# A change to a kernel

A Trainium2 kernel in raw Bass. Each change is traced through the code before it is run; then its result is given, and at the end why.

## The kernel

This version passes the check below. Parts that the changes do not touch are left out, as marked.

~~~python
from contextlib import ExitStack
import concourse.bass as bass
from concourse import mybir
F32 = mybir.dt.float32
F32R = mybir.dt.float32r
F16 = mybir.dt.float16
I32 = mybir.dt.int32
ALU = mybir.AluOpType
ACT = mybir.ActivationFunctionType
AX = mybir.AxisListType
ds = bass.ds
P = 128
EPS = 1e-5
def build_program(nc, a, out):
    N, C = a["x"].shape
    (E,) = a["src"].shape
    HID = a["W_rel"].shape[1]
# ... lines 18 to 21 left out
    WN = 125
    NW = N // WN
# ... lines 24 to 29 stand in the diff
    NG = NW // GW
# ... lines 31 to 33 left out
    KT = HID // P
    CT = C // P
    GATES = (0, 2, 3)
    MT = 3 * KT
# ... lines 38 to 43 left out
    RP = N // P
    LR = 4
# ... lines 46 to 48 left out
    with ExitStack() as ctx:
        def sb(name, shape, dt=F32):
            return ctx.enter_context(nc.sbuf_tensor(name, shape, dt))
        def sem(name):
            return ctx.enter_context(nc.semaphore(name))
# ... lines 54 to 61 left out
        wih_h = sb("wih_h", [P, KT, MT, P], F32R)
        wih_l = sb("wih_l", [P, KT, MT, P], F32R)
# ... lines 64 to 67 left out
        wxs_h = sb("wxs_h", [P, CT, HG], F32R)
# ... lines 69 to 75 stand in the diff
        hl_l = sb("hl_l", [P, KT, 2 * P], F32R)
        at_h = sb("at_h", [P, CT, 2 * P], F32R)
# ... lines 78 to 82 left out
        xin = sb("xin", [P, 2, C])
        x2 = sb("x2", [P, 2, C])
        x2_h = sb("x2_h", [P, 2, C], F32R)
# ... lines 86 to 92 stand in the diff
        norm = sb("norm", [P, HG])
        swt = sb("swt", [P, 2, KT, WN])
        biasx = sb("biasx", [P, HG])
        ident = sb("ident", [P, P])
# ... lines 97 to 101 left out
        didx = sb("didx", [P, 2, CH], I32)
        ones = sb("ones", [P, 1])
# ... lines 104 to 111 stand in the diff
        stats = sb("stats", [P, 2, LR, 6])
# ... lines 113 to 122 left out
        col = sb("col", [P, 8])
        coli = sb("coli", [P, 1], I32)
# ... lines 125 to 133 left out
        pick = scratch[:, 8400:8400 + NW + 2]
        hot_words = oneh[:, :, :, :].rearrange("p a b c -> p (a b c)").bitcast(F32)
# ... lines 136 to 143 stand in the diff
        bxb = swt[:, :, :, :].rearrange("p a b c -> p (a b c)")[:, 256:256 + KT * P].rearrange(
# ... lines 145 to 155 left out
        bfx, tokens, tokt, qt, kt, vv, att, attt, tmp = (carve(G, HG) for _ in range(9))
# ... lines 157 to 164 stand in the diff
        v_h, v_l = (w[:, FB * 1024:(FB + 1) * 1024].rearrange("p (j c) -> p j c", c=C) for w in (wih_hf, wih_lf))
        ps = ctx.enter_context(nc.psum_tensor("ps", [P, 8, 512], F32))
        SUM_A, SUM_B, XA, XX, HA, HB, TOK = 0, 1, 2, 3, 4, 5, 6
# ... lines 168 to 171 left out
        ld_small, ld_w1, ld_wih, ld_wx, ld_wfc = (sem(n) for n in ("ld_small", "ld_w1", "ld_wih", "ld_wx", "ld_wfc"))
        ld_rows = sem("ld_rows")
        ln_in = [sem(f"ln_in{k}") for k in range(3)]
# ... lines 175 to 182 stand in the diff
        w1_free, wprep_t, wprep_h, wprep_l, wxt_t, wxt_c, wxs_m, wxs_c, w_ready = (
            sem(n) for n in ("w1_free", "wprep_t", "wprep_h", "wprep_l", "wxt_t", "wxt_c", "wxs_m", "wxs_c", "w_ready"))
# ... lines 185 to 188 left out
        gen_rows = [sem(f"gen_rows{k}") for k in range(3)]
# ... lines 190 to 196 stand in the diff
        gen_in = sem("gen_in")
# ... lines 198 to 203 stand in the diff
            sem(n) for n in ("y_mm", "x2_step", "var_done", "sd_done", "rstd_done", "res_done", "res_st"))
# ... lines 205 to 208 left out
        swt_mm, swt_done, swt_st, tok_mm = sem("swt_mm"), sem("swt_done"), sem("swt_st"), sem("tok_mm")
# ... lines 210 to 234 left out
        def three(eng, dst, wh, wl, xh, xl, first, last):
            eng.matmul(dst, wh, xh, start=first, stop=False)
            eng.matmul(dst, wh, xl, start=False, stop=False)
            return eng.matmul(dst, wl, xh, start=False, stop=last)
        @block.sync
        def _(sp):
# ... lines 241 to 250 left out
            def store_chunk(k):
                sp.wait_ge(ln_hi, k + 1)
                sp.wait_ge(ln_lo[k % 2], k // 2 + 1)
                if k < NCH:
                    dst = table[0:RP * P, :].rearrange("(p r) c -> p r c", p=P)[:, k * LR:(k + 1) * LR, :]
# ... lines 256 to 259 left out
            load_chunk(1)
# ... lines 261 to 270 stand in the diff
            sp.dma_start(bsl, a["b_slice"].partition_broadcast(P)).then_inc(ld_small, 16)
# ... lines 272 to 277 stand in the diff
                sp.dma_start(t[E:EP].rearrange("(p b) -> p b", p=P), idx[:, 0, :]).then_inc(ld_pads, 16)
# ... lines 279 to 300 left out
            with sp.If(general):
# ... lines 302 to 309 left out
                sp.wait_ge(gen_st, 16 * NW + 16)
# ... lines 311 to 318 stand in the diff
            def turn(t, gather, gnn, ffn, ahead):
                if gather:
# ... lines 321 to 335 left out
                if gnn:
# ... lines 337 to 339 left out
                    for u, v in PARTS:
                        sp.dma_start(xin[u:v, :, :], pair_rows(a["x"], p, C)[u:v]).then_inc(x_in, 16)
                if ahead:
                    edges(t + 1, 1)
# ... lines 344 to 354 stand in the diff
            sp.wait_ge(wprep_t, MT)
            sp.dma_start(raw[:, 0:KT * C].rearrange("p (k n) -> p k n", n=C),
# ... lines 357 to 369 left out
            def f_load(n, k):
# ... lines 371 to 375 left out
                if not (isinstance(n, int) and n == 0):
# ... lines 377 to 383 stand in the diff
# ... lines 384 to 391 left out
        def after(eng, s, n):
            if not (isinstance(n, int) and n <= 0):
                eng.wait_ge(s, n)
        def valid(x):
            return x.rearrange("p k (e n) -> p (k e) n", n=P)[:, :, 0:WN]
# ... lines 397 to 402 stand in the diff
# ... lines 403 to 408 left out
        def _(pool):
# ... lines 410 to 416 left out
            pool.memset(ones[:, :], 1.0).then_inc(consts, 1)
            pool.memset(eps[:, :], EPS).then_inc(consts, 1)
            pool.iota(sidx[:, 0, :], [[0, CH]], base=0, channel_multiplier=0).then_inc(pads_set, 1)
            pool.iota(didx[:, 0, :], [[0, CH]], base=NOWHERE, channel_multiplier=0).then_inc(pads_set, 1)
# ... lines 421 to 433 stand in the diff
# ... lines 434 to 436 left out
            pool.wait_ge(plan_done, 2)
            general = pool.value_load(flag_i[0:1, 0:1], min_val=0, max_val=1)
            def gather(e, j, done):
                pool.indirect_dma_start(ring[:, e, j, :], None, table,
                                        bass.IndirectOffsetOnAxis(ap=sidx[:, e, j:j + 1], axis=0)).then_inc(done, 16)
# ... lines 442 to 451 left out
            def gathers(p):
                for e in range(2):
                    for k, used in enumerate((half_used[e], sum_done[e])):
                        if k == 0:
# ... lines 456 to 463 stand in the diff
# ... lines 464 to 475 left out
        def _(act):
# ... lines 477 to 521 left out
            def norm_x2(p):
                act.wait_ge(rstd_done, 2 * p + 2)
                act.wait_ge(res_done, p + 1)
                for e in range(2):
                    act.activation(x2[0:WN, e, :], x2[0:WN, e, :], ACT.Identity,
                                   bias=nmr[0:WN, 0, e:e + 1], scale=rstd[0:WN, 0, e:e + 1]).then_inc(x2_norm, 1)
                act.wait_ge(x2_norm, 2 * p + 2)
                after(act, tok_mm, p)
# ... lines 530 to 536 stand in the diff
                                   bias=brel[:, m:m + 1]).then_inc(h_act, 1)
                act.wait_ge(h_act, KT * p + 2 * q + 2)
                act.activation(h_h[:, 2 * q:2 * q + 2, :], hf[:, 2 * q:2 * q + 2, :], ACT.Copy).then_inc(h_hi, 1)
# ... lines 540 to 565 stand in the diff
                    relu_h(t - 1, 0)
                if ffn:
                    dev_x2(t - 2)
                if gnn:
# ... lines 570 to 607 stand in the diff
# ... lines 608 to 626 left out
        def _(pe):
            pe.wait_ge(consts, NCONST)
            pe.wait_ge(w_ready, 4)
# ... lines 630 to 645 stand in the diff
                    pe.wait_ge(pe_step, 1)
                for ct in range(CT):
# ... lines 648 to 651 left out
# ... lines 652 to 659 stand in the diff
# ... lines 660 to 679 left out
            for n in range(MT):
# ... lines 681 to 687 left out
                for k in range(KT):
                    last = pe.transpose(ps[:, XA + n % 2, k * P:(k + 1) * P], raw[:, s * HID + k * P:s * HID + (k + 1) * P],
                                        ident[:, :])
                last.then_inc(wprep_t, 1)
# ... lines 692 to 701 stand in the diff
# ... lines 702 to 705 left out
                for e in range(2):
# ... lines 707 to 710 left out
                    for hh in range(CT):
                        last = pe.transpose(ps[:, XA, hh * 256 + e * P:hh * 256 + e * P + WN],
                                            agg[0:WN, e, hh * P:(hh + 1) * P], ident[0:WN, 0:WN])
                last.then_inc(xt_done, 1)
# ... lines 715 to 721 stand in the diff
                        xh, xl = ((at_h, at_l), (xt_h, xt_l))[k // CT]
# ... lines 723 to 726 left out
            def transpose_x2(p):
                pe.wait_ge(x2_norm, 2 * p + 2)
                for e in range(2):
                    for hh in range(CT):
                        last = pe.transpose(ps[:, XX, hh * 256 + e * P:hh * 256 + e * P + WN],
                                            x2[0:WN, e, hh * P:(hh + 1) * P], ident[0:WN, 0:WN])
                last.then_inc(x2t_mm, 1)
            def logits(p):
                pe.wait_ge(x2t_hi, p + 1)
                pe.wait_ge(x2t_lo, p + 1)
                for e in range(2):
                    for hh in range(CT):
                        dst = ps[0:WN, XA + e, :]
                        c = slice(e * P, e * P + WN)
# ... lines 741 to 766 stand in the diff
                pe.wait_ge(sw_lo, p + 1)
                for hh in range(CT):
                    for e in range(2):
                        c = slice(hh * P, (hh + 1) * P)
                        for i, (wx, s) in enumerate(((x2_h, sw_h), (x2_h, sw_l), (x2_l, sw_h))):
                            end = isinstance(p, int) and p == NP - 1 and e == 1 and i == 2
                            last = pe.matmul(ps[:, TOK + hh, :], wx[0:WN, e, c], s[0:WN, e, :], start=False, stop=end,
                                             skip_group_check=not end)
                last.then_inc(tok_mm, 1)
# ... lines 776 to 785 left out
            def turn(t, gather, gnn, ffn, ahead):
# ... lines 787 to 790 left out
                if gnn:
# ... lines 792 to 818 stand in the diff
# ... lines 819 to 884 left out
        def _(dve):
            steps = [0]
            def link(ins):
                steps[0] += 1
                ins.then_inc(dve_step, 1)
                dve.wait_ge(dve_step, steps[0])
# ... lines 891 to 903 left out
            def ln_scale(k):
# ... lines 905 to 908 left out
                dve.scalar_tensor_tensor(out=nmr[0:n, q, 0:rows], in0=mv[0:n, q, 0:rows, 0], scalar=-1.0,
                                         in1=rstd[0:n, q, 0:rows], op0=ALU.mult, op1=ALU.mult).then_inc(ln_rstd, 1)
            def plan_a():
# ... lines 912 to 932 stand in the diff
                link(dve.tensor_scalar(row[:, 2, 1:2], row[:, 2, 0:1], float(CAP), None, ALU.is_gt))
                link(dve.tensor_scalar(row[:, 2, 2:3], ps[0:1, 1, 0:1], float(E), None, ALU.is_lt))
                link(dve.tensor_tensor(row[:, 2, 3:4], row[:, 2, 1:2], row[:, 2, 2:3], ALU.max))
                dve.tensor_copy(flag_i[:, :], row[:, 2, 3:4]).then_inc(plan_done, 1)
                link(dve.tensor_scalar(row[:, 3, 0:NW], row[:, 0, 0:NW], -1.0, float(E), ALU.mult, ALU.add))
                link(dve.tensor_scalar(row[:, 4, 0:NW], row[:, 3, 0:NW], row[:, 2, 3:4], None, ALU.mult))
                dve.tensor_tensor(base_i[:, 0:NW], row[:, 0, 0:NW], row[:, 4, 0:NW], ALU.add).then_inc(plan_done, 1)
            def bias_rows():
# ... lines 941 to 953 stand in the diff
                for ct in range(CT):
# ... lines 955 to 960 left out
                dve.tensor_tensor(b3, b3, rtemp[:, :].unsqueeze(2).to_broadcast([P, H, G]), ALU.mult).then_inc(wxs_c, 1)
# ... lines 962 to 967 stand in the diff
# ... lines 968 to 984 left out
# ... lines 985 to 990 stand in the diff
# ... lines 991 to 1012 left out
            def hots(p, e):
                dve.wait_ge(idx_in[e], 32 * p + 32)
                after(dve, sum_done[e], p)
                one_hots(e, e, wbase[:, ds(2 * p + e, 1)], rel_done[e], p + 1, hot_done[e])
# ... lines 1017 to 1035 left out
            def norm_x2(p):
# ... lines 1037 to 1046 left out
                for e in range(2):
                    dve.bn_stats(stats[0:WN, 0, e, :], x2[0:WN, e, :]).then_inc(x2_step, 1)
                dve.wait_ge(x2_step, 4 * p + 4)
                dve.tensor_tensor(xin[0:WN, :, :], x2[0:WN, :, :], bout[0:WN, :].unsqueeze(1).to_broadcast([WN, 2, C]),
# ... lines 1051 to 1056 stand in the diff
                dve.scalar_tensor_tensor(out=nmr[0:WN, 0, 0:2], in0=mv[0:WN, 0, 0:2, 0], scalar=-1.0,
                                         in1=rstd[0:WN, 0, 0:2], op0=ALU.mult, op1=ALU.mult).then_inc(rstd_done, 1)
# ... lines 1059 to 1073 left out
            def softmax(p):
                dve.wait_ge(lg_mm, 2 * p + 2)
                after(dve, swt_mm, 2 * p)
                after(dve, sw_hi, p)
                dve.tensor_tensor(sw[0:WN, :, :], ps[0:WN, XA:XA + 2, :],
                                  biasx[0:WN, :].unsqueeze(1).to_broadcast([WN, 2, HG]), ALU.add).then_inc(sm_step, 1)
                dve.wait_ge(sm_step, 4 * p + 1)
                dve.tensor_reduce(mx8[0:WN, :], heads(sw), AX.X, ALU.max).then_inc(sm_step, 1)
                dve.wait_ge(sm_step, 4 * p + 2)
                dve.tensor_tensor(heads(sw), heads(sw), mx8[0:WN, :].unsqueeze(2).to_broadcast([WN, 2 * H, G]),
                                  ALU.subtract).then_inc(lg_sub, 1)
            def softmax_end(p):
                dve.wait_ge(lg_exp, p + 1)
                dve.tensor_reduce(sm8[0:WN, :], heads(sw), AX.X, ALU.add).then_inc(sm_step, 1)
                dve.wait_ge(sm_step, 4 * p + 3)
                dve.reciprocal(rs8[0:WN, :], sm8[0:WN, :]).then_inc(sm_step, 1)
                dve.wait_ge(sm_step, 4 * p + 4)
                dve.tensor_tensor(heads(sw), heads(sw), rs8[0:WN, :].unsqueeze(2).to_broadcast([WN, 2 * H, G]),
                                  ALU.mult).then_inc(sw_done, 1)
                dve.wait_ge(sw_done, p + 1)
                for e in range(2):
                    after(dve, norm_add, 2 * p + e)
                    dve.tensor_tensor(norm[0:WN, :], norm[0:WN, :], sw[0:WN, e, :], ALU.add).then_inc(norm_add, 1)
            def low_sw(p):
                dve.wait_ge(sw_hi, p + 1)
# ... lines 1099 to 1118 stand in the diff
                if ffn:
# ... lines 1120 to 1158 stand in the diff
                    hots(0, 1)
# ... lines 1160 to 1262 left out
~~~

## The check

Each version is built for the chip and then run in the instruction-level simulator with its race detector on. The run must end, and the outputs must be finite and agree with the reference within bounds. A version can fail by a data race, a semaphore race, a deadlock, NaN or inf, wrong values, a read of memory that it has not written, or a refusal by the build. The simulator fills memory that was never written with NaN and refuses most reads of bytes that still belong to an earlier tile. The race detector takes semaphore waits and drains, with what follows from them, as order. Queue order serves between TensorE's matmuls and transposes, except in the row-tile case below; on another engine it does not order a compute instruction's write after an earlier compute instruction's read, whatever the distance. It also counts as data races, when nothing orders them, two engines on one PSUM bank and 32-partition quadrant, reads included; two matmuls from different row tiles of one tiling mode into one bank and quadrant; and two Pool instructions in which different Q7 cores both read or both write the same 16 partitions, the cores being counted from each operand's start partition. A wait on an engine's compute instruction covers its earlier compute instructions. Most reads of SBUF or PSUM bytes last written under another tensor's name are refused, padding included.

## Change 1, to the kernel above

~~~diff
--- before.py
+++ after.py
@@ -24,6 +24,8 @@
     NP = NW // 2
     CH = 18
     HALF = CH // 2
+    LANDS = ((0, 1, 2), (5, 6, 7), (3, 4, 8))
+    LAND = 48
     CAP = CH * P
     ROUNDS = -(-E // CAP)
     GW = 5
@@ -69,7 +71,6 @@
         wxs_l = sb("wxs_l", [P, CT, HG], F32R)
         ring = sb("ring", [P, 2, CH, 2 * C], F16)
         oneh = sb("oneh", [P, 2, CH, P], F16)
-        hf = sb("hf", [P, KT, 2 * P])
         h_h = sb("h_h", [P, KT, 2 * P], F32R)
         h_l = sb("h_l", [P, KT, 2 * P], F32R)
         hl_h = sb("hl_h", [P, KT, 2 * P], F32R)
@@ -86,7 +87,10 @@
         x2_l = sb("x2_l", [P, 2, C], F32R)
         x2t_h = sb("x2t_h", [P, CT, 2 * P], F32R)
         x2t_l = sb("x2t_l", [P, CT, 2 * P], F32R)
-        gate = sb("gate", [P, 3, KT, 2 * P])
+        gate = sb("gate", [P, 2, 3, HID])
+        brow = sb("brow", [P, HID], F32R)
+        ones_r = sb("ones_r", [P, P], F32R)
+        msk = sb("msk", [P, 2])
         sw = sb("sw", [P, 2, HG])
         sw_h = sb("sw_h", [P, 2, HG], F32R)
         sw_l = sb("sw_l", [P, 2, HG], F32R)
@@ -104,8 +108,6 @@
         bfc = sb("bfc", [P, C])
         bout = sb("bout", [P, C])
         brel = sb("brel", [P, KT])
-        bgate = sb("bgate", [P, KT, 3])
-        braw = sb("braw", [P, 2, 3, KT])
         temp8 = sb("temp8", [P, H])
         rtemp = sb("rtemp", [P, H])
         extra = sb("extra", [P, 2, C])
@@ -136,8 +138,11 @@
         edge_f = hot_words[:, 0:ER + 1]
         edge_le = hot_words[:, 1000:1000 + ER]
         raw = gate[:, :, :, :].rearrange("p a b c -> p (a b c)")
+        hf = gate[:, 1, 0:2, :].rearrange("p a (k n) -> p (a k) n", n=2 * P)
         wx_raw = sw[:, :, :]
-        wxt = hf[:, :, :]
+        wxt = raw[:, 4 * HID:6 * HID]
+        BR = 66
+        bst = [x2[:, :, :].rearrange("p e c -> p (e c)"), xin[:, :, :].rearrange("p e c -> p (e c)")]
         wsl = swt[:, :, :, :].rearrange("p a b c -> p (a b c)")[:, 0:G]
         bsl = swt[:, :, :, :].rearrange("p a b c -> p (a b c)")[:, 64:64 + G]
         bxc = swt[:, :, :, :].rearrange("p a b c -> p (a b c)")[:, 128:128 + KT]
@@ -157,8 +162,7 @@
         ost = tokens
         flat_swt = swt[:, :, :, :].rearrange("p a b c -> p (a b c)")
         fsw = [raw[:, k * 1024:k * 1024 + 2 * KT * WN] for k in range(3)] + [flat_swt]
-        fres = [hf[:, 2 * k:2 * k + 2, :].rearrange("p a b -> p (a b)").rearrange("p (e c) -> p e c", e=2)
-                for k in range(2)] + [x2[:, :, :], xin[:, :, :]]
+        fres = [hot_words[:, k * 2 * C:(k + 1) * 2 * C].rearrange("p (e c) -> p e c", e=2) for k in range(2)] + [x2[:, :, :], xin[:, :, :]]
         fo = [sw[:, k, :].rearrange("p (e c) -> p e c", e=2) for k in range(2)] + [agg[:, :, :], extra[:, :, :]]
         wih_hf, wih_lf = (w[:, :, :, :].rearrange("p a b c -> p (a b c)") for w in (wih_h, wih_l))
         fsw_h, fsw_l = ([w[:, k * 1024:k * 1024 + 2 * KT * WN] for k in range(FB)] for w in (wih_hf, wih_lf))
@@ -175,8 +179,7 @@
         ln_out = [sem(f"ln_out{k}") for k in range(2)]
         consts, dve_step, pe_step, pool_step = (
             sem(n) for n in ("consts", "dve_step", "pe_step", "pool_step"))
-        pads_set, plan_m, plan_pw, plan_row, plan_cnt, plan_t, plan_done = (
-            sem(n) for n in ("pads_set", "plan_m", "plan_pw", "plan_row", "plan_cnt", "plan_t", "plan_done"))
+        pads_set, plan_v, plan_pe, plan_done = (sem(n) for n in ("pads_set", "plan_v", "plan_pe", "plan_done"))
         ln_var, ln_sd, ln_rstd, ln_x, ln_hi = (
             sem(n) for n in ("ln_var", "ln_sd", "ln_rstd", "ln_x", "ln_hi"))
         ln_lo = [sem(f"ln_lo{k}") for k in range(2)]
@@ -190,7 +193,7 @@
         idx_in = [sem(f"idx_in{e}") for e in range(2)]
         rel_done = [sem(f"rel_done{e}") for e in range(2)]
         hot_done = [sem(f"hot_done{e}") for e in range(2)]
-        rows_in = [[sem(f"rows_in{e}{k}") for k in range(2)] for e in range(2)]
+        rows_in = [[[sem(f"rows_in{e}{k}{q}") for q in range(3)] for k in range(2)] for e in range(2)]
         half_used = [sem(f"half_used{e}") for e in range(2)]
         sum_done = [sem(f"sum_done{e}") for e in range(2)]
         agg_done = [sem(f"agg_done{e}") for e in range(2)]
@@ -198,6 +201,7 @@
         xn_in, x_in = sem("xn_in"), sem("x_in")
         xt_done, xsplit_a, xsplit_v = sem("xt_done"), sem("xsplit_a"), sem("xsplit_v")
         h_mm, h_act, h_hi, h_lo = sem("h_mm"), sem("h_act"), sem("h_hi"), sem("h_lo")
+        bias_ready, hlt_mm = sem("bias_ready"), sem("hlt_mm")
         gate_mm, gate_act, cell_v, cell_t, cell_out, hl_hi, hl_lo = (
             sem(n) for n in ("gate_mm", "gate_act", "cell_v", "cell_t", "cell_out", "hl_hi", "hl_lo"))
         y_mm, x2_step, var_done, sd_done, rstd_done, res_done, res_st = (
@@ -261,10 +265,6 @@
             load_chunk(2)
             with nc.allow_non_contiguous_dma(reason="bias vectors go down the partitions once"):
                 sp.dma_start(brel[:, :], a["b_rel"].rearrange("(k p) -> p k", p=P)).then_inc(ld_small, 16)
-                for j, g in enumerate(GATES):
-                    for q, b in enumerate(("b_ih", "b_hh")):
-                        v = a[b][g * HID:(g + 1) * HID].rearrange("(k p) -> p k", p=P)
-                        sp.dma_start(braw[:, q, j, :], v).then_inc(ld_small, 16)
                 sp.dma_start(bxc, a["b_x"].rearrange("(k p) -> p k", p=P)).then_inc(ld_small, 16)
             sp.dma_start(bfc[:, :], a["b_fc"].partition_broadcast(P)).then_inc(ld_small, 16)
             sp.dma_start(bout[:, :], a["b_out"].partition_broadcast(P)).then_inc(ld_small, 16)
@@ -272,6 +272,11 @@
             sp.dma_start(temp8[:, :], a["temperature"].rearrange("a h b c -> (a h b c)").partition_broadcast(P)).then_inc(ld_small, 16)
             for k in range(2):
                 sp.dma_start(wsl[k * D:(k + 1) * D, :], a["W_slice"]).then_inc(ld_small, 16)
+            sp.wait_ge(pads_set, 4)
+            for j, g in enumerate(GATES):
+                for q, b in enumerate(("b_ih", "b_hh")):
+                    sp.dma_start(bst[q][32 * j:32 * j + 2, :],
+                                 a[b][g * HID:(g + 1) * HID].partition_broadcast(2)).then_inc(ld_small, 16)
             sp.dma_start(wx_raw, a["W_x"].rearrange("(k p) n -> p k n", p=P)).then_inc(ld_wx, 16)
             sp.wait_ge(pads_set, 2)
             for idx, t in ((sidx, srcp), (didx, dstp)):
@@ -311,8 +316,9 @@
             def edges(p, e):
                 w = 2 * p + e
                 if not (isinstance(p, int) and p == 0):
-                    sp.wait_ge(rows_in[e][0], 16 * HALF * p)
-                    sp.wait_ge(rows_in[e][1], 16 * HALF * p)
+                    for k in range(2):
+                        for q in range(3):
+                            sp.wait_ge(rows_in[e][k][q], LAND * p)
                     sp.wait_ge(rel_done[e], p)
                 base = sp.value_load(base_i[0:1, ds(w, 1)], min_val=0, max_val=E)
                 load_edges(base, e, idx_in[e])
@@ -344,11 +350,12 @@
             edges(0, 0)
             edges(0, 1)
             sp.wait_ge(w1_free, 2)
+            sp.wait_ge(wxs_m, 1)
             for q in range(2):
                 if q:
                     sp.wait_ge(wprep_t, MT // 2)
                 for n in range(q * MT // 2, (q + 1) * MT // 2):
-                    f, g = n // 3, GATES[n % 3]
+                    f, g = n % KT, GATES[n // KT]
                     r = g * HID + f * P
                     s = n % (MT // 2)
                     sp.dma_start(raw[:, s * HID:(s + 1) * HID], a["W_ih"][r:r + P, :]).then_inc(ld_wih, 16)
@@ -377,7 +384,6 @@
                     sp.wait_ge(f_out[k], n + 1)
                 for u, v in PARTS:
                     sp.dma_start(fres[k][u:v], pair_rows(res, p, C)[u:v]).then_inc(f_res[k], 16)
-            sp.wait_ge(cell_out, KT * NP)
             sp.wait_ge(hl_lo, 2 * NP)
             sp.wait_ge(x2t_mm, NP)
             sp.wait_ge(x2_lo, NP)
@@ -397,6 +403,7 @@
         def bank_valid(b):
             return ps[:, b, :].rearrange("p (q n) -> p q n", n=P)[:, :, 0:WN]
         NCONST = 8
+        NGT = 6
         def ln_low(eng, k):
             n, rows = (P, LR) if k < NCH else (REST, 1)
             q = k % 2
@@ -421,13 +428,15 @@
             pool.wait_ge(pool_step, 1)
             pool.affine_select(out=ident[:, :], in_=ident[:, :], compare_op=ALU.not_equal, fill=1.0,
                                base=0, pattern=[[-1, P]], channel_multiplier=1).then_inc(consts, 1)
+            for x in bst:
+                pool.memset(x[0:BR, :], 0.0).then_inc(pads_set, 1)
             for x in (at_h, at_l, xt_h, xt_l):
                 pool.memset(x[:, :, :].bitcast(F32), 0.0).then_inc(w_ready, 1)
             pool.memset(norm[:, :], 0.0).then_inc(consts, 1)
             pool.memset(pick[:, :], 0.0).then_inc(consts, 1)
             ln_low(pool, 1)
             ln_low(pool, 3)
-            pool.wait_ge(plan_row, 1)
+            pool.wait_ge(plan_v, 3)
             pool.indirect_dma_start(edge_i[0:NW + 1, 0:ER], None, dstp[0:E].rearrange("(p b) -> p b", b=ER),
                                     bass.IndirectOffsetOnAxis(ap=coli[0:NW + 1, 0:1], axis=0)).then_inc(ld_rows, 16)
             for k in range(5, NCH - 1, 2):
@@ -456,8 +465,10 @@
                             pool.wait_ge(idx_in[e], 32 * p + 32)
                         after(pool, used, p)
                         pool.sem_inc(gather_go, 1)
-                        for j in range(k * HALF, (k + 1) * HALF):
-                            gather(e, j, rows_in[e][k])
+                        for j in range(HALF):
+                            q = [j in x for x in LANDS].index(True)
+                            gather(e, k * HALF + j, rows_in[e][k][q])
+                        pool.wait_ge(rows_in[e][k][1], LAND * p + LAND)
             gathers(0)
             with pool.Fori(1, NP) as p:
                 gathers(p)
@@ -530,7 +541,7 @@
                 act.activation(x2_h[0:WN, :, :], x2[0:WN, :, :], ACT.Copy).then_inc(x2_hi, 1)
             def relu_h(p, q):
                 if q == 0:
-                    after(act, hl_lo, 2 * p)
+                    after(act, hlt_mm, 2 * p)
                 act.wait_ge(h_mm, 2 * p + q + 1)
                 for m in (2 * q, 2 * q + 1):
                     act.activation(hf[:, m, :], ps[:, HA + q, (m % 2) * 256:(m % 2) * 256 + 256], ACT.Relu,
@@ -540,26 +551,24 @@
             def split_x2t(p):
                 act.wait_ge(x2t_mm, p + 1)
                 act.activation(valid(x2t_h[:, :, :]), bank_valid(XX), ACT.Copy).then_inc(x2t_hi, 1)
-            def gates(p, first, end):
-                for n in range(first, end):
-                    f, g = n // 3, n % 3
-                    act.wait_ge(gate_mm, MT // 2 * p + n // 2 + 1)
-                    if n == 0:
-                        after(act, cell_out, KT * p)
-                    s = n % 4
-                    act.activation(gate[:, g, f, :], ps[:, HA + s // 2, (s % 2) * 256:(s % 2) * 256 + 256], ACT.Tanh,
-                                   bias=bgate[:, f, g:g + 1], scale=1.0 if g == 1 else 0.5).then_inc(gate_act, 1)
-            def tanh_c(p, f):
-                act.wait_ge(cell_v, KT * p + f + 1)
-                act.activation(gate[:, 1, f, :], gate[:, 0, f, :], ACT.Tanh, scale=0.5).then_inc(cell_t, 1)
+            def gate_out(p, n):
+                e, j = n // 3, n % 3
+                act.wait_ge(gate_mm, NGT * p + n + 1)
+                if n == 0:
+                    after(act, hlt_mm, 2 * p)
+                act.activation(gate[0:WN, e, j, :], ps[0:WN, HA + n % 2, :], ACT.Tanh,
+                               scale=1.0 if j == 1 else 0.5).then_inc(gate_act, 1)
+            def tanh_c(p, e):
+                act.wait_ge(cell_v, 2 * p + e + 1)
+                act.activation(gate[0:WN, e, 1, :], gate[0:WN, e, 0, :], ACT.Tanh, scale=0.5).then_inc(cell_t, 1)
             def copy_swt(p, e):
                 act.wait_ge(swt_mm, 2 * p + e + 1)
                 act.activation(swt[:, e, :, :], bank_valid(XA + e), ACT.Copy).then_inc(swt_done, 1)
-            def high_hl(p, q):
-                if q == 0:
+            def high_hl(p, e):
+                if e == 0:
                     after(act, y_mm, p)
-                act.wait_ge(cell_out, KT * p + 2 * q + 2)
-                act.activation(hl_h[:, 2 * q:2 * q + 2, :], hf[:, 2 * q:2 * q + 2, :], ACT.Copy).then_inc(hl_hi, 1)
+                act.wait_ge(hlt_mm, 2 * p + e + 1)
+                act.activation(hl_h[:, :, e * P:e * P + WN], bank_valid(HA + e), ACT.Copy).then_inc(hl_hi, 1)
             def turn(t, gather, gnn, ffn, ahead):
                 if gnn:
                     split_x(t - 1)
@@ -570,38 +579,39 @@
                     relu_h(t - 1, 1)
                 if ffn:
                     norm_x2(t - 2)
+                if gnn:
+                    gate_out(t - 1, 0)
+                if ffn:
                     split_x2t(t - 2)
                 if gnn:
-                    gates(t - 1, 0, 4)
+                    gate_out(t - 1, 1)
                     tanh_c(t - 1, 0)
+                    gate_out(t - 1, 2)
                 if ffn:
                     act.wait_ge(lg_sub, t - 1)
                     act.activation(sw[0:WN, :, :], sw[0:WN, :, :], ACT.Exp).then_inc(lg_exp, 1)
                 if gnn:
-                    gates(t - 1, 4, 8)
-                    tanh_c(t - 1, 1)
-                    gates(t - 1, 8, 10)
+                    gate_out(t - 1, 3)
                 if ffn:
                     p = t - 2
                     act.wait_ge(sw_done, p + 1)
                     after(act, tok_mm, p)
                     act.activation(sw_h[0:WN, :, :], sw[0:WN, :, :], ACT.Copy).then_inc(sw_hi, 1)
                 if gnn:
-                    tanh_c(t - 1, 2)
-                    gates(t - 1, 10, 12)
-                    high_hl(t - 1, 0)
-                    tanh_c(t - 1, 3)
-                if ffn:
-                    after(act, swt_st, 16 * (t - 2))
-                    copy_swt(t - 2, 0)
-                if gnn:
-                    high_hl(t - 1, 1)
+                    gate_out(t - 1, 4)
+                    tanh_c(t - 1, 1)
+                    gate_out(t - 1, 5)
                 if ffn:
                     p = t - 2
+                    after(act, swt_st, 16 * p)
+                    copy_swt(p, 0)
                     copy_swt(p, 1)
                     act.wait_ge(swt_done, 2 * p + 2)
                     act.dma_start(swt_d[ds(p, 1)].rearrange("a p n -> p (a n)"),
                                   swt[:, :, :, :].rearrange("p e j n -> p (e j n)")).then_inc(swt_st, 16)
+                if gnn:
+                    high_hl(t - 1, 0)
+                    high_hl(t - 1, 1)
             lo, hi = turns(turn)
             with act.Fori(lo, hi) as t:
                 turn(t, True, True, True, True)
@@ -630,16 +640,16 @@
             zeros = at_h[:, :, :].rearrange("p k n -> p (k n)")
             for b in (TOK, TOK + 1):
                 pe.matmul(ps[:, b, :], zeros[:, 0:P], zeros, start=True, stop=False).then_inc(tok_zero, 1)
-            pe.wait_ge(plan_m, 2)
+            pe.wait_ge(plan_v, 2)
             pe.matmul(ps[0:NW + 1, 0, 0:1], pick[0:WN, 0:NW + 1], ones[0:WN, 0:1], start=True, stop=True)
-            pe.matmul(ps[0:1, 1, 0:1], col[0:WN, 0:1], ones[0:WN, 0:1], start=True, stop=True).then_inc(plan_pw, 1)
+            pe.matmul(ps[0:1, 1, 0:1], col[0:WN, 0:1], ones[0:WN, 0:1], start=True, stop=True).then_inc(plan_pe, 1)
             pe.wait_ge(ld_wx, 16)
             for ct in range(CT):
                 for j in range(KT):
                     last = pe.transpose(ps[:, XA + ct, j * P:(j + 1) * P], wx_raw[:, ct, j * P:(j + 1) * P], ident[:, :])
             last.then_inc(wxt_t, 1)
             pe.wait_ge(wxt_c, 2)
-            wx4 = wxt.rearrange("p a b -> p (a b)").rearrange("p (c j n) -> p c j n", c=CT, j=KT)
+            wx4 = wxt.rearrange("p (c j n) -> p c j n", c=CT, j=KT)
             for h in (*range(0, H, 2), *range(1, H, 2)):
                 u = (h % 2) * D
                 if h == 1:
@@ -652,8 +662,8 @@
                 if h == H - 2:
                     last.then_inc(pe_step, 1)
             last.then_inc(wxs_m, 1)
-            pe.wait_ge(plan_cnt, 1)
-            pe.transpose(ps[0:1, 1, 64:64 + NW + 1], col[0:NW + 1, 3:4], ident[0:NW + 1, 0:NW + 1]).then_inc(plan_t, 1)
+            pe.wait_ge(plan_v, 4)
+            pe.transpose(ps[0:1, 1, 64:64 + NW + 1], col[0:NW + 1, 3:4], ident[0:NW + 1, 0:NW + 1]).then_inc(plan_pe, 1)
             pe.wait_ge(plan_done, 2)
             general = pe.value_load(flag_i[0:1, 0:1], min_val=0, max_val=1)
             with pe.If(general):
@@ -692,10 +702,12 @@
             def sums_of(p, e, k):
                 if k == 0:
                     pe.wait_ge(hot_done[e], p + 1)
-                pe.wait_ge(rows_in[e][k], 16 * HALF * p + 16 * HALF)
-                for j in range(k * HALF, (k + 1) * HALF):
-                    last = pe.matmul(ps[0:WN, SUM_A + e, :], oneh[:, e, j, 0:WN], ring[:, e, j, :],
-                                     start=(j == 0), stop=(j == CH - 1))
+                for q in range(3):
+                    pe.wait_ge(rows_in[e][k][q], LAND * p + LAND)
+                    for i in LANDS[q]:
+                        j = k * HALF + i
+                        last = pe.matmul(ps[0:WN, SUM_A + e, :], oneh[:, e, j, 0:WN], ring[:, e, j, :],
+                                         start=(j == 0), stop=(j == CH - 1))
                 last.then_inc(half_used[e] if k == 0 else sum_done[e], 1)
             def transpose_x(p, swt_before):
                 for e in range(2):
@@ -715,7 +727,8 @@
             def graph_layer(p):
                 pe.wait_ge(xsplit_a, 5 * p + 5)
                 pe.wait_ge(xsplit_v, p + 1)
-                after(pe, gate_act, MT * p)
+                after(pe, hl_hi, 2 * p)
+                after(pe, hl_lo, 2 * p)
                 for m in range(KT):
                     dst = ps[:, HA + m // 2, (m % 2) * 256:(m % 2) * 256 + 256]
                     for k in range(2 * CT):
@@ -741,26 +754,35 @@
                         last = three(pe, dst, x2t_h[:, hh, c], x2t_l[:, hh, c], wxs_h[:, hh, :], wxs_l[:, hh, :],
                                      hh == 0, hh == CT - 1)
                     last.then_inc(lg_mm, 1)
-            def cell_gates(p, n0, n1):
-                if n0 == 0:
+            def cell_gate(p, n):
+                e, j = n // 3, n % 3
+                dst = ps[0:WN, HA + n % 2, :]
+                if n == 0:
                     pe.wait_ge(h_hi, 2 * p + 2)
                     pe.wait_ge(h_lo, 2 * p + 2)
-                for n in range(n0, n1):
-                    s = n % 4
-                    if n >= 4 and n % 2 == 0:
-                        pe.wait_ge(gate_act, MT * p + n - 2)
-                    dst = ps[:, HA + s // 2, (s % 2) * 256:(s % 2) * 256 + 256]
-                    for k in range(KT):
-                        last = three(pe, dst, wih_h[:, k, n, :], wih_l[:, k, n, :], h_h[:, k, :], h_l[:, k, :],
-                                     k == 0, k == KT - 1)
-                    if n % 2:
-                        last.then_inc(gate_mm, 1)
-            def token_sums(p):
+                if n >= 2:
+                    pe.wait_ge(gate_act, NGT * p + n - 1)
+                pe.matmul(dst, ones_r[32 * j:32 * j + 2, 0:WN], brow[32 * j:32 * j + 2, :], start=True, stop=False)
+                c = slice(e * P, e * P + WN)
+                m = slice(KT * j, KT * (j + 1))
+                for k in range(KT):
+                    last = three(pe, dst, h_h[:, k, c], h_l[:, k, c], wih_h[:, k, m, :].rearrange("p a b -> p (a b)"),
+                                 wih_l[:, k, m, :].rearrange("p a b -> p (a b)"), False, k == KT - 1)
+                last.then_inc(gate_mm, 1)
+            def transpose_hl(p, e):
+                pe.wait_ge(cell_out, 2 * p + e + 1)
+                pe.wait_ge(gate_act, NGT * p + 5 + e)
+                for k in range(KT):
+                    last = pe.transpose(ps[:, HA + e, k * P:k * P + WN], gate[0:WN, e, 2, k * P:(k + 1) * P],
+                                        ident[0:WN, 0:WN])
+                last.then_inc(hlt_mm, 1)
+            def transpose_sw(p):
                 pe.wait_ge(sw_done, p + 1)
                 for e in range(2):
                     for j in range(KT):
                         last = pe.transpose(ps[:, XA + e, j * P:j * P + WN], sw[0:WN, e, j * P:(j + 1) * P], ident[0:WN, 0:WN])
                     last.then_inc(swt_mm, 1)
+            def token_sums(p):
                 pe.wait_ge(x2_hi, p + 1)
                 pe.wait_ge(x2_lo, p + 1)
                 pe.wait_ge(sw_hi, p + 1)
@@ -792,27 +814,37 @@
                     graph_layer(t - 1)
                 if gather:
                     sums_of(t, 0, 0)
-                if ffn:
-                    transpose_x2(t - 2)
                 if gnn:
                     if isinstance(t, int) and t == 1:
                         pe.wait_ge(wprep_h, MT + 2)
                         pe.wait_ge(wprep_l, MT + 2)
-                    cell_gates(t - 1, 0, 4)
+                        pe.wait_ge(bias_ready, 2)
+                    cell_gate(t - 1, 0)
+                if ffn:
+                    transpose_x2(t - 2)
+                if gnn:
+                    cell_gate(t - 1, 1)
                 if gather:
                     sums_of(t, 0, 1)
                 if ffn:
                     logits(t - 2)
                 if gnn:
-                    cell_gates(t - 1, 4, 8)
+                    cell_gate(t - 1, 2)
+                    cell_gate(t - 1, 3)
                 if gather:
                     if ffn:
                         pe.wait_ge(x2_step, 4 * (t - 2) + 1)
                     sums_of(t, 1, 0)
                 if gnn:
-                    cell_gates(t - 1, 8, MT)
+                    cell_gate(t - 1, 4)
+                    cell_gate(t - 1, 5)
                 if gather:
                     sums_of(t, 1, 1)
+                if ffn:
+                    transpose_sw(t - 2)
+                if gnn:
+                    transpose_hl(t - 1, 0)
+                    transpose_hl(t - 1, 1)
                 if ffn:
                     token_sums(t - 2)
             lo, hi = turns(turn)
@@ -912,21 +944,21 @@
                 dve.wait_ge(ld_tab, 32)
                 link(dve.tensor_copy(edge_f[0:WN, 0:1], edge_i[0:WN, 0:1]))
                 dve.tensor_scalar(pick[0:WN, 0:NW + 1], wbase[0:WN, 0:NW + 1], edge_f[0:WN, 0:1], None,
-                                  ALU.is_gt).then_inc(plan_m, 1)
+                                  ALU.is_gt).then_inc(plan_v, 1)
                 link(dve.tensor_tensor(edge_le[0:WN, :], edge_i[0:WN, 0:ER], edge_i[0:WN, 1:ER + 1], ALU.is_le))
-                dve.tensor_reduce(col[0:WN, 0:1], edge_le[0:WN, :], AX.X, ALU.add).then_inc(plan_m, 1)
+                dve.tensor_reduce(col[0:WN, 0:1], edge_le[0:WN, :], AX.X, ALU.add).then_inc(plan_v, 1)
             def plan_b():
-                dve.wait_ge(plan_pw, 1)
+                dve.wait_ge(plan_pe, 1)
                 link(dve.tensor_scalar(col[0:NW + 1, 1:2], ps[0:NW + 1, 0, 0:1], 1.0, 0.0, ALU.subtract, ALU.max))
-                dve.tensor_copy(coli[0:NW + 1, :], col[0:NW + 1, 1:2]).then_inc(plan_row, 1)
+                dve.tensor_copy(coli[0:NW + 1, :], col[0:NW + 1, 1:2]).then_inc(plan_v, 1)
             def plan_c():
                 dve.wait_ge(ld_rows, 16)
                 link(dve.tensor_scalar(edge_le[0:NW + 1, :], edge_i[0:NW + 1, 0:ER], col[0:NW + 1, 7:8], None, ALU.is_lt))
                 link(dve.tensor_reduce(col[0:NW + 1, 2:3], edge_le[0:NW + 1, :], AX.X, ALU.add))
                 dve.scalar_tensor_tensor(out=col[0:NW + 1, 3:4], in0=col[0:NW + 1, 1:2], scalar=float(ER),
-                                         in1=col[0:NW + 1, 2:3], op0=ALU.mult, op1=ALU.add).then_inc(plan_cnt, 1)
+                                         in1=col[0:NW + 1, 2:3], op0=ALU.mult, op1=ALU.add).then_inc(plan_v, 1)
             def plan_d():
-                dve.wait_ge(plan_t, 1)
+                dve.wait_ge(plan_pe, 2)
                 link(dve.tensor_copy(row[:, 0, 0:NW + 1], ps[0:1, 1, 64:64 + NW + 1]))
                 link(dve.tensor_tensor(row[:, 1, 0:NW], row[:, 0, 1:NW + 1], row[:, 0, 0:NW], ALU.subtract))
                 link(dve.tensor_reduce(row[:, 2, 0:1], row[:, 1, 0:NW], AX.X, ALU.max))
@@ -941,13 +973,9 @@
                 dve.wait_ge(ld_small, 16 * (1 + 6 + 1 + 3 + 1 + 2))
                 link(dve.tensor_scalar(rtemp[:, :], temp8[:, :], 0.1, 5.0, ALU.max, ALU.min))
                 link(dve.reciprocal(rtemp[:, :], rtemp[:, :]))
-                for g in range(3):
-                    link(dve.tensor_tensor(bgate[:, :, g], braw[:, 0, g, :], braw[:, 1, g, :], ALU.add))
-                for g in (0, 2):
-                    link(dve.tensor_scalar(bgate[:, :, g], bgate[:, :, g], 0.5, None, ALU.mult))
                 link(dve.tensor_copy(bxb, bxc.unsqueeze(2).to_broadcast([P, KT, P])))
                 dve.wait_ge(wxt_t, 1)
-                wx4 = wxt.rearrange("p a b -> p (a b)").rearrange("p (c n) -> p c n", c=CT)
+                wx4 = wxt.rearrange("p (c n) -> p c n", c=CT)
                 dve.tensor_copy(wx4, ps[:, XA:XA + 2, :]).then_inc(wxt_c, 2)
             def slice_weights():
                 dve.wait_ge(wxs_m, 1)
@@ -962,6 +990,17 @@
                 dve.wait_ge(wprep_h, 1)
                 dve.wait_ge(wxs_c, 2)
                 dve.tensor_tensor(wxs_l[:, :, :], sw[:, :, :], wxs_h[:, :, :].bitcast(F32), ALU.subtract).then_inc(wprep_l, 1)
+            def gate_bias():
+                tri = ident[:, 0:96].rearrange("p (a b) -> p a b", b=32)
+                dve.tensor_scalar(ones_r[:, :], ident[:, :], 0.0, 1.0, ALU.mult, ALU.add).then_inc(bias_ready, 1)
+                for q in range(2):
+                    dve.tensor_reduce(msk[:, q:q + 1], tri[:, :, q], AX.X, ALU.add)
+                link(dve.tensor_tensor(bst[0][0:BR, :], bst[0][0:BR, :], bst[1][0:BR, :], ALU.add))
+                link(dve.tensor_copy(brow[0:BR, :], bst[0][0:BR, :]))
+                link(dve.tensor_tensor(bst[1][0:BR, :], bst[0][0:BR, :], brow[0:BR, :].bitcast(F32), ALU.subtract))
+                link(dve.tensor_scalar(bst[1][0:BR, :], bst[1][0:BR, :], msk[0:BR, 1:2], None, ALU.mult))
+                dve.scalar_tensor_tensor(out=brow[0:BR, :], in0=brow[0:BR, :].bitcast(F32), scalar=msk[0:BR, 0:1],
+                                         in1=bst[1][0:BR, :], op0=ALU.mult, op1=ALU.add).then_inc(bias_ready, 1)
             ln_stats(0)
             for k in range(NCH + 1):
                 ln_scale(k)
@@ -985,6 +1024,7 @@
             dve.tensor_tensor(w1_l[:, :, :], raw[:, 0:4 * HID].rearrange("p (k n) -> p k n", n=HID),
                               w1_h[:, :, :].bitcast(F32), ALU.subtract).then_inc(w1_free, 1)
             slice_weights()
+            gate_bias()
             general = dve.value_load(flag_i[0:1, 0:1], min_val=0, max_val=1)
             def one_hots(e, idx, base, rel_sem, rel_n, hot_sem):
                 dve.tensor_scalar(rel[:, e, :], didx[:, idx, :], base, None, ALU.subtract).then_inc(rel_sem, 1)
@@ -1051,6 +1091,7 @@
                                   ALU.add).then_inc(res_done, 1)
                 for e in range(2):
                     dve.bn_aggr(mv[0:WN, 0, e, :], stats[0:WN, 0, e, :]).then_inc(var_done, 1)
+            def scale_x2(p):
                 dve.wait_ge(sd_done, p + 1)
                 dve.reciprocal(rstd[0:WN, 0, 0:2], sd[0:WN, 0, 0:2]).then_inc(rstd_done, 1)
                 dve.wait_ge(rstd_done, 2 * p + 1)
@@ -1099,20 +1140,19 @@
                 after(dve, tok_mm, p)
                 dve.tensor_tensor(sw_l[0:WN, :, :], sw[0:WN, :, :], sw_h[0:WN, :, :].bitcast(F32),
                                   ALU.subtract).then_inc(sw_lo, 1)
-            def cell_c(p, f):
-                dve.wait_ge(gate_act, MT * p + 3 * f + 3)
-                dve.scalar_tensor_tensor(out=gate[:, 0, f, :], in0=gate[:, 0, f, :], scalar=1.0, in1=gate[:, 1, f, :],
-                                         op0=ALU.add, op1=ALU.mult).then_inc(cell_v, 1)
-            def cell_o(p, f):
-                dve.wait_ge(cell_t, KT * p + f + 1)
-                dve.scalar_tensor_tensor(out=hf[:, f, :], in0=gate[:, 2, f, :], scalar=1.0, in1=gate[:, 1, f, :],
-                                         op0=ALU.add, op1=ALU.mult).then_inc(cell_out, 1)
-            def low_hl(p, q):
-                if q == 0:
-                    after(dve, y_mm, p)
-                dve.wait_ge(hl_hi, 2 * p + q + 1)
-                dve.tensor_tensor(hl_l[:, 2 * q:2 * q + 2, :], hf[:, 2 * q:2 * q + 2, :],
-                                  hl_h[:, 2 * q:2 * q + 2, :].bitcast(F32), ALU.subtract).then_inc(hl_lo, 1)
+            def cell_c(p, e):
+                dve.wait_ge(gate_act, NGT * p + 3 * e + 2)
+                dve.scalar_tensor_tensor(out=gate[0:WN, e, 0, :], in0=gate[0:WN, e, 0, :], scalar=1.0,
+                                         in1=gate[0:WN, e, 1, :], op0=ALU.add, op1=ALU.mult).then_inc(cell_v, 1)
+            def cell_o(p, e):
+                dve.wait_ge(cell_t, 2 * p + e + 1)
+                dve.wait_ge(gate_act, NGT * p + 3 * e + 3)
+                dve.scalar_tensor_tensor(out=gate[0:WN, e, 2, :], in0=gate[0:WN, e, 2, :], scalar=1.0,
+                                         in1=gate[0:WN, e, 1, :], op0=ALU.add, op1=ALU.mult).then_inc(cell_out, 1)
+            def low_hl(p, e):
+                dve.wait_ge(hl_hi, 2 * p + e + 1)
+                dve.tensor_tensor(hl_l[:, :, e * P:e * P + WN], bank_valid(HA + e),
+                                  hl_h[:, :, e * P:e * P + WN].bitcast(F32), ALU.subtract).then_inc(hl_lo, 1)
             def turn(t, gather, gnn, ffn, ahead):
                 if gnn:
                     split_x(t - 1)
@@ -1120,39 +1160,39 @@
                     norm_x2(t - 2)
                 if gnn:
                     low_h(t - 1, 0)
+                if ffn:
+                    scale_x2(t - 2)
+                if gnn:
                     low_h(t - 1, 1)
                 if ffn:
                     low_x2(t - 2)
+                if gather and gnn:
+                    hots(t, 1)
+                if ffn:
                     low_x2t(t - 2)
                 if gnn:
                     cell_c(t - 1, 0)
-                    cell_o(t - 1, 0)
                 if gather:
                     add_halves(t, 0)
+                if ffn:
+                    softmax(t - 2)
+                if gnn:
+                    cell_o(t - 1, 0)
                 if ahead:
                     hots(t + 1, 0)
                 if ffn:
-                    softmax(t - 2)
+                    softmax_end(t - 2)
                 if gnn:
                     cell_c(t - 1, 1)
                 if ffn:
-                    softmax_end(t - 2)
+                    low_sw(t - 2)
                 if gnn:
                     cell_o(t - 1, 1)
-                    cell_c(t - 1, 2)
-                if ffn:
-                    low_sw(t - 2)
-                if gnn:
-                    cell_o(t - 1, 2)
-                    cell_c(t - 1, 3)
-                    cell_o(t - 1, 3)
                 if gather:
                     add_halves(t, 1)
                 if gnn:
                     low_hl(t - 1, 0)
                     low_hl(t - 1, 1)
-                if ahead:
-                    hots(t + 1, 1)
             hots(0, 0)
             for n in range(MT):
                 if n == MT // 2:
~~~

### Trace

1. Hunks in order.
- LANDS and LAND=48 added.
- `hf`, `bgate`, `braw` go. `gate` becomes [P,2,3,HID]. `brow`, `ones_r`, `msk` are new.
- `hf` becomes a view of `gate[:,1,0:2]`, `wxt` becomes `raw[4*HID:6*HID]`, `bst` views x2 and xin, `fres[0:2]` moves to `hot_words`.
- Plan semaphores merge into `plan_v` and `plan_pe`. `rows_in` gets a third index. `bias_ready` and `hlt_mm` are new.
- SP: bias rows load to `bst` after `pads_set` 4, `wxs_m` is waited before W_ih, W_ih order changes, the final `cell_out` wait goes.
- Pool: `bst` memsets, gathers split by LANDS, one added wait.
- ACT: `gate_out`, `tanh_c`, `high_hl` by e. PE: token-major gates, a bias matmul, `transpose_hl`, `transpose_sw`. DVE: `gate_bias`, `scale_x2`, cells by e, `hots(t,1)` moved.

2. Sizes. HID=512, C=256, KT=4. `gate` stays at 3072 floats. Freed: hf 4096 B, bgate 48, braw 96. Added: 2048+512+8. SBUF shrinks. Semaphores grow by 8+2-3=7; the full list is partly left out.

3. `ld_small`: does the old total still hold? brel 1, bxc 1, three broadcasts, temp8 1, wsl 2, bst 6 make 14. The wait `16 * (1 + 6 + 1 + 3 + 1 + 2)` is 14*16, the full total. `pads_set`: two iotas and two bst memsets make the 4 that SP waits on, all from Pool, with no printed SP dependency before them.

4. Merged plan semaphores. `plan_v`: plan_a gives 1 and 2 (PE waits 2), plan_b 3 (Pool waits 3), plan_c 4 (PE waits 4). All come from DVE. `plan_pe` is 1 then 2, all from PE. No foreign increment can meet a wait.

5. Gathers. Each q holds three gathers, 3*16=48. PE waits `LAND * p + LAND`: 48 at p=0, 96 at p=1. k=1 visits j=9,10,11,14,15,16,12,13,17, so stop at 17 is last; k=0 starts with j=0. Could round p+1 fill round p's wait early? Pool waits `half_used` or `sum_done` first, so no. Pool's own wait on q=1 follows the issue of all nine, so it cannot block itself.

6. `wxt` in raw floats 2048..3072. W1 uses 0..2048, disjoint. W_ih slots 4 and 5 overwrite wxt; `sp.wait_ge(wxs_m, 1)` is raised by the matmul right after the last one that reads it. PE gets there without anything SP issues later.

7. `gate_bias`. `tri[:, :, q]` picks columns q, 32+q, 64+q, so `msk[:,q]` marks those partitions. Rows 32j and 32j+1 both hold b_ih+b_hh; brow becomes the rounded high part, bst[1] the remainder, then row 32j keeps high and 32j+1 keeps low. BR=66 covers row 65. The unlinked reduces are covered by later `link` waits. Is ident ordered for DVE? `wxt_t` comes from PE after `consts`. The 0.5 on i and o biases is now ACT's scale over sum plus bias; tanh(0.5(x+b)) is unchanged.

8. Is xin's first real load ordered after gate_bias reads bst[1]? SP passes `sp.wait_ge(wprep_t, MT)` first. The waits in the PE transposes (lines 681 to 687) are left out, so the link through DVE's low copies cannot be quoted. x2 is last read by a linked instruction, and its next printed writer is on DVE.

9. Weight order. n=j*4+f on loading (`n % KT`, `GATES[n // KT]`); PE reads m=4j..4j+4, giving gate j over 512 columns. Stationary [P,125], moving [P,512], output one bank, F32R operands written as F32R.

10. Bias matmul. K=2 at partitions 0, 32, 64, legal starts. Start=True on it and `first=False` in `three` open one group over the same rows and bank. Do row tiles clash? n=0 (row 0) and n=2 (row 64) share HA, but n=2 waits `gate_act` NGT*p+1, after n=0's whole group. n=1 and n=3 are alike; n=4 waits 3 and n=5 waits 4. The K=128 matmuls that follow belong to another tiling mode with one row tile, outside the named conflict.

11. Banks HA/HB. `transpose_hl` e=0 waits gate_act 5 (n=4 read HA), e=1 waits 6 (n=5 read HB). ACT reads bank e before `hl_hi`, then DVE reads it; ACT's next read is the other bank. `graph_layer(p)` waits hl_hi and hl_lo 2p, so both readers are finished at p=1, a middle pair and NP-1.

12. `hf` over `gate[:,1,0:2]`. gate_out n=3 overwrites it; DVE's low_h read precedes `h_lo`, which PE waited for before cell_gate 0, and ACT waits gate_mm 4. The next relu waits hlt_mm 2p, behind cell_out 2p and all gate matmuls, so h_h is free too. W_fc in raw 0..1024 against gate_out 0: PE waits wprep_h and wprep_l MT+2 first.

13. Cell. cell_c e waits gate_act 3e+2, tanh_c waits cell_v, cell_o waits cell_t and gate_act 3e+3. With p=0, e=1 that is 5 then 6; at p=NP-1 it is 6NP-1 and 6NP. low_hl lost its y_mm wait, but hl_hi follows ACT's `after(act, y_mm, p)`.

14. hots(t,1). Setup does t=0, and turns 1..NP-1 with gather and gnn do the rest, once each. SP's edges(t+1,1) waits rel_done t+1, now raised inside turn t; DVE's idx_in 32t+32 came from turn t-1, and the printed DVE work before it needs nothing after that SP point.

15. Cycle test of a steady turn. PE cg0 needs low_h 1, which follows scale_x2 (dev_x2 on ACT precedes relu 1). ACT split_x2t needs transpose_x2, after cg0, whose inputs need no gate_out. cg3 needs gate_out 1; exp needs softmax, after logits, before cg2. softmax_end follows exp; cell_c 1 needs gate_out 4, after sw_hi. copy_swt needs transpose_sw, after sums(t,1,1); high_hl follows it. No cycle. token_sums dropped sw_done but waits sw_hi and sw_lo.

16. Final phase. `fres[0:2]` takes 1024 of oneh's 2304 words. hl_lo 2NP follows hlt_mm 2NP, behind every PE sum, so oneh and gate are free without the cell_out wait. Any users of x2, xin in the general path are left out.

17. Weighing. No printed line yields a fault. The riskiest new access is hf sharing gate with gate_out 3 and 4, closed by `pe.wait_ge(h_lo, 2 * p + 2)` and by ACT's `after(act, hlt_mm, 2 * p)`. Residual risk lies in the K=2 row tiles beside full matmuls and in unseen first waits for xin. The forecast is that the version will pass.

Verdict before the run: it passes the check (chance of passing: 81 in 100).

### Result

The version passed the check. It also gave the right result on a Trainium2 chip.

## Why change 1 passed

A near version failed with a semaphore race:

~~~text
SemaphoreRace: Pool (I-860) waits for semaphore $160 rows_in00 >= 128, which can be met by Pool (I-834) (incremented it to 16), Pool (I-837) (incremented it to 32), Pool (I-840) (incremented it to 48), Pool (I-843) (incremented it to 64), Pool (I-846) (incremented it to 80), Pool (I-849) (incremented it to 96), Pool (I-852) (incremented it to 112), Pool (I-855) (incremented it to 128) and also by Pool (I-837) (incremented it to 32), Pool (I-840) (incremented it to 48), Pool (I-843) (incremented it to 64), Pool (I-846) (incremented it to 80), Pool (I-849) (incremented it to 96), Pool (I-852) (incremented it to 112), Pool (I-855) (incremented it to 128), Pool (I-858) (incremented it to 144): o [cut]
~~~

From that version to this one (the hunks that bear on the fault; 9 others are left out):

~~~diff
--- before.py
+++ after.py
@@ -25,4 +25,6 @@
     CH = 18
     HALF = CH // 2
+    LANDS = ((0, 1, 2), (5, 6, 7), (3, 4, 8))
+    LAND = 48
     CAP = CH * P
     ROUNDS = -(-E // CAP)
@@ -193,5 +194,5 @@
         rel_done = [sem(f"rel_done{e}") for e in range(2)]
         hot_done = [sem(f"hot_done{e}") for e in range(2)]
-        rows_in = [[sem(f"rows_in{e}{k}") for k in range(2)] for e in range(2)]
+        rows_in = [[[sem(f"rows_in{e}{k}{q}") for q in range(3)] for k in range(2)] for e in range(2)]
         half_used = [sem(f"half_used{e}") for e in range(2)]
         sum_done = [sem(f"sum_done{e}") for e in range(2)]
@@ -316,6 +317,7 @@
                 w = 2 * p + e
                 if not (isinstance(p, int) and p == 0):
-                    sp.wait_ge(rows_in[e][0], 16 * HALF * p)
-                    sp.wait_ge(rows_in[e][1], 16 * HALF * p)
+                    for k in range(2):
+                        for q in range(3):
+                            sp.wait_ge(rows_in[e][k][q], LAND * p)
                     sp.wait_ge(rel_done[e], p)
                 base = sp.value_load(base_i[0:1, ds(w, 1)], min_val=0, max_val=E)
@@ -464,7 +466,8 @@
                         after(pool, used, p)
                         pool.sem_inc(gather_go, 1)
-                        for j in range(k * HALF, (k + 1) * HALF):
-                            gather(e, j, rows_in[e][k])
-                        pool.wait_ge(rows_in[e][k], 16 * HALF * p + 16 * (HALF - 1))
+                        for j in range(HALF):
+                            q = [j in x for x in LANDS].index(True)
+                            gather(e, k * HALF + j, rows_in[e][k][q])
+                        pool.wait_ge(rows_in[e][k][1], LAND * p + LAND)
             gathers(0)
             with pool.Fori(1, NP) as p:
@@ -700,8 +703,10 @@
                 if k == 0:
                     pe.wait_ge(hot_done[e], p + 1)
-                pe.wait_ge(rows_in[e][k], 16 * HALF * p + 16 * HALF)
-                for j in range(k * HALF, (k + 1) * HALF):
-                    last = pe.matmul(ps[0:WN, SUM_A + e, :], oneh[:, e, j, 0:WN], ring[:, e, j, :],
-                                     start=(j == 0), stop=(j == CH - 1))
+                for q in range(3):
+                    pe.wait_ge(rows_in[e][k][q], LAND * p + LAND)
+                    for i in LANDS[q]:
+                        j = k * HALF + i
+                        last = pe.matmul(ps[0:WN, SUM_A + e, :], oneh[:, e, j, 0:WN], ring[:, e, j, :],
+                                         start=(j == 0), stop=(j == CH - 1))
                 last.then_inc(half_used[e] if k == 0 else sum_done[e], 1)
             def transpose_x(p, swt_before):
~~~

The easiest place to break is the Pool wait added in `gathers`. The near version sent nine gathers of a half, each adding 16, to one semaphore and then ran `pool.wait_ge(rows_in[e][k], 16 * HALF * p + 16 * (HALF - 1))`. That is 128 of 144 at p=0. The message shows this: `rows_in00 >= 128` can be met by I-834 to I-855, or by I-837 to I-858, so any eight of nine unordered completions satisfy it.

Here `gather(e, k * HALF + j, rows_in[e][k][q])` spreads the nine over three semaphores by `LANDS`. `pool.wait_ge(rows_in[e][k][1], LAND * p + LAND)` asks for 48 at p=0, exactly three gathers times 16. All three must finish, so no other subset fits. Round p+1 cannot help meet it, because those gathers are issued after that wait and after `after(pool, used, p)`. PE and SP also wait for whole multiples of `LAND` on each of the three.

The deciding rule, that a wait must not be open to different sets of increments, comes from the check and the message. The Trainium skill's DMA page adds that an intermediate count does not tell which bytes have landed.

The trace in hindsight. The forecast was right. Step 5 decided the risk that the near version exposes: three gathers, 3*16=48, against waits of `LAND * p + LAND`, with reuse held by `half_used` or `sum_done`. It closed early filling by the next round and self-blocking; it did not spell out that a wait below the full total of these unordered gathers would race. Step 8 is wrong on one point: it puts the next printed writer of x2 on DVE, but no printed DVE line outside `gate_bias` writes x2. The next printed writer is ACT's `act.activation(x2[0:WN, e, :], x2[0:WN, e, :], ACT.Identity,` in `norm_x2`, and a DVE writer could only stand in the left-out lines. Step 8 also left the ordering of xin's first real load open on left-out lines, and step 16 left open any users of x2 and xin in the general path. Step 2 took HID=512 and C=256 from unprinted shapes. The pass settles, for the check, step 8's xin load and the K=2 bias matmuls that step 17 called residual; the chip run gave the right result.

To carry over. When DMA completions are regrouped over semaphores, or a throttling wait is added on one, check that every increment that a waited value does not count is ordered after that wait or after the increments that it counts.
